# A change to a kernel

A Trainium2 kernel in raw Bass. Each change is traced through the code before it is run; then its result is given, and at the end why.

## The inputs

The reference program's inputs, by name, type and shape:

~~~text
L0_attn_inputs: float32 [8, 2048, 512]
L0_attn_W_rkv: float32 [512, 1536]
L0_attn_b_rkv: float32 [1536]
L0_attn_W_o: float32 [512, 512]
L0_attn_b_o: float32 [512]
L0_attn_nu_log: float32 [512]
L0_attn_gamma_log: float32 [512]
L0_ffn_W_r: float32 [512, 512]
L0_ffn_W_k: float32 [512, 512]
L0_ffn_W_v: float32 [512, 512]
L0_ffn_mu_r: float32 [512]
L0_ffn_mu_k: float32 [512]
~~~

## The kernel

This version passes the check below. Parts that the changes do not touch are left out, as marked.

~~~python
import math
from contextlib import ExitStack
import concourse.bass as bass
from concourse import mybir
F32 = mybir.dt.float32
F32R = mybir.dt.float32r
ALU = mybir.AluOpType
ACT = mybir.ActivationFunctionType
P = 128
H = 512
NC = H // P
TB = 512
NT = TB // P
HALF = TB // 2
# ... lines 15 to 17 left out
EPS_DEN = 1e-6
class Step:
# ... lines 20 to 24 left out
    def exists(self):
        return self.batch is not None or 0 <= self.s < self.blocks
    def first_of_batch(self):
        return self.s % self.per_batch == 0
    def first(self):
        return self.batch is None and self.s == 0
    def second(self):
        return self.batch is None and self.s == 1
    def last(self):
        return self.batch is None and self.s == self.blocks - 1
    def in_finale(self):
        return self.batch is None and self.s >= self.blocks - 2
    def block(self):
        return self.s if self.batch is None else self.batch * self.per_batch + self.s
    def count(self, per_step, n):
        if self.batch is None:
            v = per_step * self.s + n
            return v if v > 0 else None
        return self.batch * (per_step * self.per_batch) + (per_step * self.s + n)
def wait(eng, sem, value):
    if value is not None:
        eng.wait_ge(sem, value)
# ... lines 47 to 53 stand in the diff
FINALE = [(name, back, first + i, bank + i) for name, back, first, n, bank in [
    ("WO", 1, 0, 4, 0), ("T", 1, 0, 4, 0), ("K", 1, 0, 4, 0), ("WO", 0, 0, 4, 4), ("R", 1, 0, 2, 0), ("V", 1, 0, 2, 2),
    ("T", 0, 0, 4, 4), ("R", 1, 2, 2, 0), ("V", 1, 2, 2, 2), ("K", 0, 0, 4, 4), ("R", 0, 0, 4, 0), ("V", 0, 0, 4, 4)]
    for i in range(n)]
def slot_of(name, index):
    return SLOTS.index((name, index))
def finale_of(s, name, index):
    back = s.blocks - 1 - s.s
    return [n for n, use in enumerate(FINALE) if use[:3] == (name, back, index)][0]
def program(nc, xT, x, w_rkv, w_o, w_r, w_k, w_v, b_rkv, b_o, nu_log, gamma_log, mu_r, mu_k, out, seq):
    tokens = x.shape[0]
    blocks = tokens // TB
    per_batch = seq // TB
    batches = blocks // per_batch
    assert len(SLOTS) % NBANK == 0 and (3 * NC) % NBANK == 0 and per_batch % 2 == 0
    x_rows = x.rearrange("(n p) h -> n p h", p=P)
    out_rows = out.rearrange("(n p) h -> n p h", p=P)
    with ExitStack() as ctx:
        def sb(name, shape, dt=F32):
            return ctx.enter_context(nc.sbuf_tensor(name, shape, dt))
        def sem(name):
            return ctx.enter_context(nc.semaphore(name))
# ... lines 76 to 83 left out
        wo_hi, wo_lo, wo_f = split("wo", [P, NC, H])
# ... lines 85 to 87 left out
        x_hi, x_lo, x_f = split("x", [P, NC, TB])
        att_hi_at = nc.sbuf_base
        att_hi, att_lo, att_f = split("att", [P, NC, TB])
        xk_hi, xk_lo, xk_f = split("xk", [P, NC, TB])
# ... lines 92 to 97 left out
        z_last = nc.alloc_sbuf_tensor_at("z_last", [P, NC, TB], F32, offset=att_hi_at)
# ... lines 99 to 101 left out
        x_first_low = nc.alloc_sbuf_tensor_at("x_first_low", [P, NC, TB], F32R, offset=z_at)
        t = sb("t", [P, HT, H])
        gate = sb("gate", [P, 2, TB])
        key = sb("key", [P, 2, TB])
        kv = sb("kv", [P, TB])
        u2 = sb("u2", [P, TB])
        zT = sb("zT", [P, NC, TB + 1])
        bo = sb("bo", [P, H])
        ident = sb("ident", [P, P])
        carry = sb("carry", [P, 2, NC])
# ... lines 112 to 117 left out
        gamma = sb("gamma", [P, NC])
# ... lines 119 to 128 left out
        bankA = [ctx.enter_context(nc.psum_tensor(f"bankA{i}", [P, TB], F32)) for i in range(NBANK)]
        bankB = [ctx.enter_context(nc.psum_tensor(f"bankB{i}", [P, 512], F32)) for i in range(NBANK)]
        def psum_of(s, name, index):
            if s.in_finale():
                bank = FINALE[finale_of(s, name, index)][3]
                return bankB[bank] if bank < NBANK else bankA[bank - NBANK]
            return bankB[slot_of(name, index) % NBANK]
        def inputs(s):
            return (xk_hi, x_first_low, xk_f) if s.first() else (x_hi, x_lo, x_f)
        def mixed_gate(s, half):
            return (xr_last_hi, xr_last_lo, xr_last_f) if s.last() and half else (xr_hi, xr_lo, xr_f)
        def mixed(s):
            return (x_hi, x_lo, x_f) if s.last() else (xk_hi, xk_lo, xk_f)
        def gate_rows(s, tile):
            return att_f[:, tile] if s.last() else t[:, tile % HT]
        def z_rows(s, tile):
            return z_last[:, :, tile * P:(tile + 1) * P] if s.last() else z[:, tile]
        def result_rows(s, tile):
            return att_f[:, tile] if s.last() else z[:, tile]
        def like_z(s, rows):
            return rows.rearrange("p (c n) -> p c n", c=NC) if s.last() else rows
        wA_loaded = [sem(f"wA_loaded{i}") for i in range(6)]
        wA_hi_made = [sem(f"wA_hi_made{i}") for i in range(6)]
        wA_lo_made = [sem(f"wA_lo_made{c}") for c in range(NC)]
        w_loaded = [sem(f"w_loaded{i}") for i in range(4)]
        w_hi_made = [sem(f"w_hi_made{i}") for i in range(4)]
        w_lo_made = [sem(f"w_lo_made{i}") for i in range(4)]
        wv_halved = sem("wv_halved")
        s_small, s_bo = sem("vectors_loaded"), sem("bo_loaded")
        s_const = sem("constants_made")
        s_actc = sem("act_constants")
        s_dvec = sem("dve_constants")
        s_id = sem("identity_made")
        s_col0 = sem("previous_column")
        k_ready, v_ready, r_ready = sem("k_ready"), sem("v_ready"), sem("r_ready")
        last_gated, last_sum, last_stats = sem("last_gated"), sem("last_sum"), sem("last_stats")
        last_mean, last_var, last_rstd, last_out = sem("last_mean"), sem("last_var"), sem("last_rstd"), sem("last_out")
        ready = {n: sem(n + "_ready") for n in ("WO", "T", "R", "K", "V")}
        x_first = [sem(f"x_first{c}") for c in range(NC)]
        x_loaded = [sem(f"x_loaded{c}") for c in range(NC)]
        y_loaded = [sem(f"y_loaded{i}") for i in range(HT)]
        stored = [sem(f"stored{i}") for i in range(NT)]
        x_hi_made, x_lo_made, x_first_lo = sem("x_hi_made"), sem("x_lo_made"), sem("x_first_lo")
        att_hi_made, att_lo_made = sem("att_hi_made"), sem("att_lo_made")
        xk_hi_made, xk_lo_made = sem("xk_hi_made"), sem("xk_lo_made")
        xr_hi_made, xr_lo_made = sem("xr_hi_made"), sem("xr_lo_made")
        ka_hi_made, ka_lo_made = sem("ka_hi_made"), sem("ka_lo_made")
        key_exp, gate_exp, gate_plus1 = sem("key_exp"), sem("gate_exp"), sem("gate_plus1")
        kv_made, u2_scanned, u2_saved, den_made = sem("kv_made"), sem("u2_scanned"), sem("u2_saved"), sem("den_made")
        scale_made, rec_made = sem("scale_made"), sem("rec_made")
        u1_scanned, u1_saved, num_made, att_made = sem("u1_scanned"), sem("u1_saved"), sem("num_made"), sem("att_made")
        sum_begun, z_made = sem("sum_begun"), sem("z_made")
        zeroed = sem("zeroed")
        columns_written = sem("columns_written")
        ln_stats = [sem(f"ln{i}_stats") for i in (1, 2)]
        ln_mean = [sem(f"ln{i}_mean") for i in (1, 2)]
        ln_var = [sem(f"ln{i}_var") for i in (1, 2)]
        ln_rstd = [sem(f"ln{i}_rstd") for i in (1, 2)]
        ln_negated = [sem(f"ln{i}_negated") for i in (1, 2)]
        ln_shift = [sem(f"ln{i}_shift") for i in (1, 2)]
        zT_copied, xk_scaled, xr_scaled = sem("zT_copied"), sem("xk_scaled"), sem("xr_scaled")
        xk_made, xr_made = sem("xk_made"), sem("xr_made")
        tanh_made, relu_made, sq_made = sem("tanh_made"), sem("relu_made"), sem("sq_made")
        o_made, y2_made, out_made = sem("o_made"), sem("y2_made"), sem("out_made")
        taken = {"V": o_made, "WO": z_made, "T": zT_copied, "R": tanh_made, "K": relu_made}
        def bank_free(eng, s, name, index):
            if s.in_finale():
                n = finale_of(s, name, index)
                bank = FINALE[n][3]
                users = [use for use in FINALE[:n] if use[3] == bank]
                if users:
                    what, back, i, _ = users[-1]
                    wait(eng, taken[what], Step(per_batch, s=blocks - 1 - back, blocks=blocks).count(NT, i + 1))
                elif bank < NBANK:
                    what, i = SLOTS[len(SLOTS) - NBANK + bank]
                    wait(eng, taken[what], Step(per_batch, s=blocks - 3, blocks=blocks).count(NT, i + 1))
                else:
                    group = 2 * NBANK + bank - NBANK
                    wait(eng, (key_exp, gate_exp, kv_made)[group % 3], s.count(NC, group // 3 + 1))
# ... lines 208 to 210 left out
            wait(eng, taken[what], (s if n >= 0 else s.back(1)).count(NT, i + 1))
        pieces = [(0, slice(which, which + 1)) for which in ORDER] + [(c, slice(0, 3)) for c in range(1, NC)]
        w_A = [(wrkv_hi[:, c, n], wrkv_lo[:, c, n], wrkv_f[:, c, n], w_rkv[:, c, n]) for c, n in pieces]
        w_rest = [(wo_hi[:], wo_lo[:], wo_f[:], w_o), (wr_hi[:], wr_lo[:], wr_f[:], w_r),
                  (wk_hi[:], wk_lo[:], wk_f[:], w_k), (wv_hi[:], wv_lo[:], wv_f[:], w_v)]
        W_WO, W_R, W_K, W_V = range(4)
# ... lines 217 to 227 left out
        def _(sp):
# ... lines 229 to 240 left out
            def load_weight(i):
                if i == W_WO:
                    sp.dma_start(bo[:], b_o).then_inc(s_bo, 16)
                load(w_rest[i], w_loaded[i])
            def store(s, half):
                for tile in range(HT * half, HT * half + HT):
                    if not s.last() or tile < NT - 1:
# ... lines 248 to 251 left out
            def load_rows(s, half):
                for i in range(HT):
                    tile = HT * half + i
                    wait(sp, sum_begun, s.count(NT, tile - 1))
# ... lines 256 to 261 left out
            def first_block(s):
                load_first(s)
                load_weight(W_WO)
# ... lines 265 to 286 left out
                store(s, 1)
            steps(sp, first_block, step, finale)
            for tile in range(NT):
                sp.wait_ge(stored[tile], 16 * blocks)
        @block.gpsimd
        def _(pool):
            pool.memset(zT[:, :, 0:1], 0.0).then_inc(s_col0, 1)
            pool.memset(zero[:], 0.0).then_inc(s_const, 1)
            pool.memset(half_pow[:], -0.5).then_inc(s_const, 1)
            pool.memset(eps_ln[:], EPS_LN).then_inc(s_const, 1)
            pool.memset(ident[:], 0.0).then_inc(s_id, 1)
            pool.wait_ge(s_id, 1)
            pool.affine_select(out=ident[:], in_=ident[:], compare_op=ALU.not_equal, fill=1.0,
                               base=0, pattern=[[-1, P]], channel_multiplier=1).then_inc(s_id, 1)
            def weight_A_low(c, place):
                which = ORDER[place]
                pool.wait_ge(wA_hi_made[place if c == 0 else 2 + c], 1)
                if c in EXACT:
                    pool.wait_ge((k_ready, v_ready, r_ready)[which], c + 1)
                pool.tensor_tensor(wrkv_lo[:, c, which], wrkv_f[:, c, which], wrkv_hi[:, c, which], ALU.subtract)\
                    .then_inc(wA_lo_made[c], 1)
            def weight_low(i, c):
                hi, lo, value, _ = w_rest[i]
                pool.wait_ge(w_hi_made[i], 1)
                pool.tensor_tensor(lo[:, c], value[:, c], hi[:, c], ALU.subtract).then_inc(w_lo_made[i], 1)
            def x_low(s, c):
                pool.wait_ge(x_hi_made, s.count(NC, c + 1))
                hi, lo, value = inputs(s)
                pool.tensor_tensor(lo[:, c], value[:, c], hi[:, c], ALU.subtract).then_inc(x_lo_made, 1)
            def att(s, c):
                pool.wait_ge(num_made, s.count(NC, c + 1))
                pool.wait_ge(rec_made, s.count(NC, c + 1))
                pool.tensor_tensor(att_f[:, c], att_f[:, c], gate[:, c % 2], ALU.mult).then_inc(att_made, 1)
            def att_low(s, c):
                pool.wait_ge(att_hi_made, s.count(NC, c + 1))
                pool.tensor_tensor(att_lo[:, c], att_f[:, c], att_hi[:, c], ALU.subtract).then_inc(att_lo_made, 1)
            def inverse_std(s, which, half):
                tiles = slice(HT * half, HT * half + HT)
                n = HT
                pool.wait_ge(ln_mean[which], s.count(NT, HT * half + HT))
                pool.tensor_tensor(ve[:, which, tiles], mv[:, which, tiles, 1], eps_ln[:, 0:n], ALU.add)\
                    .then_inc(ln_var[which], 1)
                pool.tensor_tensor(shift[:, which, tiles], zero[:, 0:n, 0], mv[:, which, tiles, 0], ALU.subtract)\
                    .then_inc(ln_negated[which], 1)
                pool.wait_ge(ln_var[which], s.count(NH, half + 1))
                pool.tensor_tensor(rstd[:, which, tiles], ve[:, which, tiles], half_pow[:, 0:n], ALU.pow)\
                    .then_inc(ln_rstd[which], 1)
                pool.wait_ge(ln_negated[which], s.count(NH, half + 1))
                pool.wait_ge(ln_rstd[which], s.count(NH, half + 1))
                pool.tensor_tensor(shift[:, which, tiles], shift[:, which, tiles], rstd[:, which, tiles], ALU.mult)\
                    .then_inc(ln_shift[which], 1)
            def mixed_keys_low(s):
                for c in range(NC):
                    pool.wait_ge(xk_hi_made, s.count(NC, c + 1))
                    hi, lo, value = mixed(s)
                    pool.tensor_tensor(lo[:, c], value[:, c], hi[:, c], ALU.subtract).then_inc(xk_lo_made, 1)
            def mixed_gate_low(s, half):
                pool.wait_ge(xr_hi_made, s.count(NH, half + 1))
                hi, lo, value = mixed_gate(s, half)
                pool.tensor_tensor(lo[:], value[:], hi[:], ALU.subtract).then_inc(xr_lo_made, 1)
            def tile_factors(s, tile):
                one = slice(tile, tile + 1)
                pool.wait_ge(ln_mean[1], s.count(NT, tile + 1))
                pool.tensor_tensor(ve[:, 1, one], mv[:, 1, one, 1], eps_ln[:, 0:1], ALU.add).then_inc(ln_var[1], 1)
                pool.tensor_tensor(shift[:, 1, one], zero[:, 0:1, 0], mv[:, 1, one, 0], ALU.subtract)\
                    .then_inc(ln_negated[1], 1)
                pool.wait_ge(ln_var[1], s.count(NH, tile + 1))
                pool.tensor_tensor(rstd[:, 1, one], ve[:, 1, one], half_pow[:, 0:1], ALU.pow).then_inc(ln_rstd[1], 1)
                pool.wait_ge(ln_negated[1], s.count(NH, tile + 1))
                pool.wait_ge(ln_rstd[1], s.count(NH, tile + 1))
                pool.tensor_tensor(shift[:, 1, one], shift[:, 1, one], rstd[:, 1, one], ALU.mult).then_inc(ln_shift[1], 1)
            def last_factor(s):
                tile = NT - 1
                pool.wait_ge(last_var, 1)
                pool.tensor_tensor(rstd[:, 1, tile:NT], ve[:, 1, tile:NT], half_pow[:, 0:1], ALU.pow)\
                    .then_inc(last_rstd, 1)
            def tile_residual(s, tile):
                pool.wait_ge(o_made, s.count(NT, tile + 1))
                pool.tensor_tensor(like_z(s, result_rows(s, tile)), like_z(s, gate_rows(s, tile)), z_rows(s, tile),
                                   ALU.add).then_inc(y2_made, 1)
            def residual(s, half):
                for tile in range(HT * half, HT * half + HT):
                    tile_residual(s, tile)
            def first_block(s):
                weight_A_low(1, 0)
                weight_A_low(1, 1)
                weight_A_low(1, 2)
                weight_A_low(2, 0)
                weight_A_low(2, 1)
                weight_A_low(2, 2)
                att(s, 0)
                for c in range(NC):
                    weight_low(W_WO, c)
                att(s, 1)
                att_low(s, 0)
                for c in range(NC):
                    x_low(s.back(-1), c)
                att(s, 2)
                att_low(s, 1)
                att_low(s, 2)
                att(s, 3)
                att_low(s, 3)
                weight_A_low(3, 0)
                weight_A_low(3, 1)
                weight_A_low(3, 2)
            def step(s):
                s1, s2 = s.back(1), s.back(2)
                if s2.exists():
                    residual(s2, 1)
                    inverse_std(s2, 1, 1)
                inverse_std(s1, 0, 0)
                inverse_std(s1, 0, 1)
                if s1.first():
                    for c in range(NC):
                        weight_low(W_R, c)
                att(s, 0)
                if s1.first():
                    for c in range(NC):
                        weight_low(W_K, c)
                mixed_keys_low(s1)
                att(s, 1)
                att_low(s, 0)
                mixed_gate_low(s1, 0)
                att(s, 2)
                mixed_gate_low(s1, 1)
                if s1.first():
                    for c in range(NC):
                        weight_low(W_V, c)
                att_low(s, 1)
                residual(s1, 0)
                att_low(s, 2)
                inverse_std(s1, 1, 0)
                att(s, 3)
                att_low(s, 3)
            def finale(s):
                s1, s2 = s.back(1), s.back(2)
# ... lines 423 to 429 left out
                att_low(s, 0)
                mixed_gate_low(s1, 0)
                att(s, 2)
                att_low(s, 1)
                att_low(s, 2)
                att(s, 3)
                att_low(s, 3)
# ... lines 437 to 452 left out
        def _(act):
            def x_high(s, c):
                if s.first():
# ... lines 456 to 469 left out
                    act.dma_start(vecs[:, i], v).then_inc(s_small, 16)
            def weight_A_high(i):
                hi, _, value, _ = w_A[i]
                act.wait_ge(wA_loaded[i], 16)
                act.activation(hi, value, ACT.Copy).then_inc(wA_hi_made[i], 1)
            def weight_high(i):
                hi, _, value, _ = w_rest[i]
                act.wait_ge(w_loaded[i], 16)
                if i == W_V:
                    act.activation(value, value, ACT.Copy, scale=GATE_SCALE).then_inc(wv_halved, 1)
                    act.wait_ge(wv_halved, 1)
                act.activation(hi, value, ACT.Copy).then_inc(w_hi_made[i], 1)
            def decay():
                act.wait_ge(s_small, 80)
                act.activation(nu[:], vecs[:, 0], ACT.Exp).then_inc(s_actc, 1)
                act.wait_ge(s_actc, 1)
                act.activation(lam[:], nu[:], ACT.Exp, scale=-1.0).then_inc(s_actc, 1)
            def gamma_exp():
                act.wait_ge(s_dvec, 1)
                act.activation(gamma[:], ngsum[:], ACT.Exp).then_inc(s_actc, 1)
            def exp_key(s, c):
# ... lines 491 to 497 stand in the diff
                act.wait_ge(r_ready, s.count(NC, c + 1))
                if s.first() and c == 0:
                    act.wait_ge(s_dvec, 3)
                wait(act, att_made, s.count(NC, c - 1))
                act.activation(gate[:, c % 2], bankA[(3 * c + 1) % NBANK][:], ACT.Exp, bias=neg_br[:, c:c + 1],
                               scale=-1.0).then_inc(gate_exp, 1)
                act.wait_ge(gate_exp, s.count(NC, c + 1))
                act.activation(gate[:, c % 2], gate[:, c % 2], ACT.Copy, bias=1.0).then_inc(gate_plus1, 1)
            def att_high(s, c):
                act.wait_ge(att_made, s.count(NC, c + 1))
                act.activation(att_hi[:, c], att_f[:, c], ACT.Copy).then_inc(att_hi_made, 1)
            def copy_zT(s):
                act.wait_ge(s_col0, s.count(1, 1))
                for c in range(NC):
                    act.wait_ge(ready["T"], s.count(NT, c + 1))
                    act.activation(zT[:, c, 1:TB + 1], psum_of(s, "T", c)[:], ACT.Copy).then_inc(zT_copied, 1)
            def previous_keys(s):
                if s.last() or s.first():
                    act.wait_ge(v_ready, s.count(NC, NC))
                else:
                    wait(act, ready["V"], s.count(NT, 0))
                _, _, value = mixed(s)
                for c in range(NC):
                    act.wait_ge(zT_copied, s.count(NC, c + 1))
                    act.activation(value[:, c], zT[:, c, 0:TB], ACT.Copy, scale=om_mu[:, 1, c:c + 1])\
                        .then_inc(xk_scaled, 1)
            def previous_gate(s, half):
                act.wait_ge(zT_copied, s.count(NC, NC))
                if not (s.last() and half):
                    wait(act, ready["R"], s.count(NT, HT * half))
# ... lines 528 to 531 left out
            def normalise_sum(s, half):
                act.wait_ge(ln_shift[0], s.count(NH, half + 1))
                for tile in range(HT * half, HT * half + HT):
                    if not s.last():
                        wait(act, stored[tile], s.back(1).count(16, 16))
                    act.activation(z_rows(s, tile), like_z(s, psum_of(s, "WO", tile)[:]), ACT.Identity,
# ... lines 538 to 557 left out
            def last_column(s):
# ... lines 559 to 562 left out
                else:
                    act.activation(zT[:, :, 0:1], zT[:, :, TB:TB + 1], ACT.Copy).then_inc(s_col0, 1)
            def tanh(s, half):
                for tile in range(HT * half, HT * half + HT):
                    act.wait_ge(ready["R"], s.count(NT, tile + 1))
                    if s.last():
                        act.wait_ge(ready["WO"], s.count(NT, NT))
                    else:
                        wait(act, y2_made, s.count(NT, tile - 1))
                    act.activation(gate_rows(s, tile), psum_of(s, "R", tile)[:], ACT.Tanh, scale=0.5)\
                        .then_inc(tanh_made, 1)
            def key_square(s, d):
                if s.last():
                    wait(act, ready["V"], s.back(1).count(NT, NT))
                    act.wait_ge(ready["K"], s.count(NT, d + 1))
                else:
                    act.wait_ge(ready["K"], s.count(NT, NT))
# ... lines 580 to 584 left out
            def first_block(s):
# ... lines 586 to 599 left out
                weight_high(W_WO)
# ... lines 601 to 701 left out
        def _(dve):
            def weight_A_low(c, place):
                which = ORDER[place]
                dve.wait_ge(wA_hi_made[place if c == 0 else 2 + c], 1)
                if c in EXACT:
                    dve.wait_ge((k_ready, v_ready, r_ready)[which], c + 1)
                dve.tensor_tensor(wrkv_lo[:, c, which], wrkv_f[:, c, which], wrkv_hi[:, c, which], ALU.subtract)\
                    .then_inc(wA_lo_made[c], 1)
            def x_low(s, c):
                dve.wait_ge(x_hi_made, s.count(NC, c + 1))
                hi, lo, value = inputs(s)
                dve.tensor_tensor(lo[:, c], value[:, c], hi[:, c], ALU.subtract)\
                    .then_inc(x_first_lo if s.first() else x_lo_made, 1)
            def zero_operand():
                dve.memset(x_hi[:, 0].bitcast(F32), 0.0).then_inc(zeroed, 1)
            def constants():
                dve.wait_ge(s_small, 80)
                dve.tensor_tensor(ngsum[:], vecs[:, 0], vecs[:, 1], ALU.add).then_inc(s_dvec, 1)
                dve.tensor_scalar(neg_br[:], b_sb[:, 2], -1.0, None, ALU.mult).then_inc(s_dvec, 1)
                dve.tensor_scalar(om_mu[:], vecs[:, 2:4], -1.0, 1.0, ALU.mult, ALU.add).then_inc(s_dvec, 1)
            def gamma_minus1():
                dve.wait_ge(s_actc, 3)
                dve.tensor_scalar(gamma[:], gamma[:], -1.0, None, ALU.add).then_inc(s_dvec, 1)
                dve.wait_ge(s_dvec, 4)
            def state(s, which, c):
                return 0.0 if s.first_of_batch() else carry[:, which, c:c + 1]
# ... lines 728 to 752 stand in the diff
                dve.wait_ge(kv_made, s.count(NC, c + 1))
                wait(dve, u1_saved, s.count(NC, c))
                dve.tensor_tensor_scan(att_f[:, c], lam_c, kv[:], state(s, 0, c), ALU.mult, ALU.add)\
                    .then_inc(u1_scanned, 1)
                dve.wait_ge(u1_scanned, s.count(NC, c + 1))
                dve.tensor_copy(carry[:, 0, c:c + 1], att_f[:, c, TB - 1:TB]).then_inc(u1_saved, 1)
                dve.wait_ge(u1_saved, s.count(NC, c + 1))
                dve.scalar_tensor_tensor(out=att_f[:, c], in0=kv[:], scalar=gamma[:, c:c + 1], in1=att_f[:, c],
                                         op0=ALU.mult, op1=ALU.add).then_inc(num_made, 1)
            def statistics(s, which, half, rows, made):
                tiles = range(HT * half, HT * half + HT)
                for tile in tiles:
                    dve.wait_ge(made, s.count(NT, tile + 1))
                    dve.bn_stats(st[:, which, tile], rows(s, tile)).then_inc(ln_stats[which], 1)
                dve.wait_ge(ln_stats[which], s.count(NT, tiles.stop))
                dve.memset(held[:], 0.0)
                for tile in tiles:
                    dve.bn_aggr(mv[:, which, tile], st[:, which, tile]).then_inc(ln_mean[which], 1)
            def begin_sum(s, half):
                for tile in range(HT * half, HT * half + HT):
                    dve.wait_ge(y_loaded[tile % HT], s.count(32, 16 * (tile // HT) + 16))
                    if s.first() and tile == 0:
                        dve.wait_ge(s_bo, 16)
                    bank_free(dve, s, "WO", tile)
                    if s.first():
                        dve.wait_ge(columns_written, WARM)
                    dve.tensor_tensor(psum_of(s, "WO", tile)[:], y[:, tile % HT], bo[:], ALU.add).then_inc(sum_begun, 1)
            def sum_rows(s, tile):
                return psum_of(s, "WO", tile)[:]
            def mix_keys(s):
                _, _, value = mixed(s)
                for c in range(NC):
                    dve.wait_ge(xk_scaled, s.count(NC, c + 1))
                    dve.scalar_tensor_tensor(out=value[:, c], in0=zT[:, c, 1:TB + 1], scalar=vecs[:, 3, c:c + 1],
                                             in1=value[:, c], op0=ALU.mult, op1=ALU.add).then_inc(xk_made, 1)
            def mix_gate(s, half):
                _, _, value = mixed_gate(s, half)
                for c in range(NC):
                    dve.wait_ge(xr_scaled, s.count(NH * NC, NC * half + c + 1))
                    dve.scalar_tensor_tensor(out=value[:, c], in0=zT[:, c, HALF * half + 1:HALF * half + HALF + 1],
                                             scalar=vecs[:, 2, c:c + 1], in1=value[:, c], op0=ALU.mult, op1=ALU.add)\
                        .then_inc(xr_made, 1)
            def key_low(s, d):
                dve.wait_ge(sq_made, s.count(NT, d + 1))
                dve.tensor_tensor(ka_lo[:, d], ka_f[:, d], ka_hi[:, d], ALU.subtract).then_inc(ka_lo_made, 1)
            def last_rows(s):
                tile = NT - 1
                rows = gate_rows(s, tile)
                dve.wait_ge(ready["V"], s.count(NT, NT))
                dve.wait_ge(tanh_made, s.count(NT, NT))
                dve.scalar_tensor_tensor(out=rows, in0=rows, scalar=1.0, in1=psum_of(s, "V", tile)[:],
                                         op0=ALU.add, op1=ALU.mult).then_inc(last_gated, 1)
                dve.wait_ge(last_gated, 1)
                dve.tensor_tensor(like_z(s, rows), like_z(s, rows), z_rows(s, tile), ALU.add).then_inc(last_sum, 1)
# ... lines 807 to 811 left out
                dve.tensor_scalar(ve[:, 1, tile:NT], mv[:, 1, tile:NT, 1], EPS_LN, None, ALU.add).then_inc(last_var, 1)
                dve.wait_ge(last_rstd, 1)
                dve.tensor_scalar(rows, rows, mv[:, 1, tile, 0:1], rstd[:, 1, tile:NT], ALU.subtract, ALU.mult)\
                    .then_inc(last_out, 1)
            def tile_gated(s, tile):
                rows = gate_rows(s, tile)
                dve.wait_ge(ready["V"], s.count(NT, tile + 1))
                dve.wait_ge(tanh_made, s.count(NT, tile + 1))
                dve.scalar_tensor_tensor(out=rows, in0=rows, scalar=1.0, in1=psum_of(s, "V", tile)[:],
                                         op0=ALU.add, op1=ALU.mult).then_inc(o_made, 1)
            def tile_statistics(s, tile):
                dve.wait_ge(y2_made, s.count(NT, tile + 1))
                dve.bn_stats(st[:, 1, tile], result_rows(s, tile)).then_inc(ln_stats[1], 1)
                dve.wait_ge(ln_stats[1], s.count(NT, tile + 1))
                dve.bn_aggr(mv[:, 1, tile], st[:, 1, tile]).then_inc(ln_mean[1], 1)
            def gated_values(s, half):
                for tile in range(HT * half, HT * half + HT):
                    dve.wait_ge(ready["V"], s.count(NT, tile + 1))
                    dve.wait_ge(tanh_made, s.count(NT, tile + 1))
                    rows = gate_rows(s, tile)
                    dve.scalar_tensor_tensor(out=rows, in0=rows, scalar=1.0, in1=psum_of(s, "V", tile)[:],
# ... lines 833 to 852 stand in the diff
                if s2.exists():
                    gated_values(s2, 1)
# ... lines 855 to 870 stand in the diff
                key_low(s1, 2)
# ... lines 872 to 877 stand in the diff
                    x_low(s.back(-1), c)
                numerator(s, 3)
            def finale(s):
                s1, s2 = s.back(1), s.back(2)
                gated_values(s2, 1)
# ... lines 883 to 899 stand in the diff
                key_low(s1, 0)
                key_low(s1, 1)
                key_low(s1, 2)
                key_low(s1, 3)
                statistics(s, 0, 0, sum_rows, ready["WO"])
                mix_gate(s1, 1)
                statistics(s, 0, 1, sum_rows, ready["WO"])
                gated_values(s1, 0)
                statistics(s1, 1, 0, result_rows, y2_made)
                mix_keys(s)
                mix_gate(s, 0)
                gated_values(s1, 1)
                statistics(s1, 1, 1, result_rows, y2_made)
                key_low(s, 0)
                key_low(s, 1)
                mix_gate(s, 1)
                key_low(s, 2)
                key_low(s, 3)
                tile_gated(s, 0)
                tile_statistics(s, 0)
                tile_gated(s, 1)
# ... lines 921 to 926 left out
        def _(pe):
            def project(s, c, place):
# ... lines 929 to 933 left out
                wait(pe, (key_exp, gate_exp, kv_made)[m % 3], of.count(NC, m // 3 + 1))
                bank = bankA[n % NBANK]
                hi, lo, value = inputs(s)
                if s.first() and c in EXACT:
                    pe.wait_ge(wA_loaded[place if c == 0 else 2 + c], 16)
                elif s.first() or s.second() and c in EXACT:
                    pe.wait_ge(wA_lo_made[c], place + 1)
                for h in range(NC):
                    w_hi, w_lo, w_f = wrkv_hi[:, c, which, h], wrkv_lo[:, c, which, h], wrkv_f[:, c, which, h]
                    if s.first() and n == 0:
                        pe.wait_ge(x_first[h], 16)
                    elif s.first() and c not in EXACT and place == 0:
                        pe.wait_ge(x_first_lo, h + 1)
                    elif n == 0:
                        pe.wait_ge(x_lo_made, s.count(NC, h + 1 - NC))
                    if s.first() and c in EXACT:
                        last = pe.matmul(bank[:], w_f, value[:, h], start=(h == 0), stop=(h == NC - 1))
                    else:
                        pe.matmul(bank[:], w_hi, hi[:, h], start=(h == 0), stop=False)
                        pe.matmul(bank[:], w_hi, lo[:, h], start=False, stop=False)
                        last = pe.matmul(bank[:], w_lo, hi[:, h], start=False, stop=(h == NC - 1))
                last.then_inc((k_ready, v_ready, r_ready)[which], 1)
            def write_columns():
                pe.wait_ge(zeroed, 1)
                for i in range(WARM):
                    pe.matmul(bankB[i % NBANK][:], x_hi[:, 0, 0:P], x_hi[:, 0], start=True, stop=True)\
                        .then_inc(columns_written, 1)
            def rows_product(s, name, index, a_hi, a_lo, tokens_at, w_hi, w_lo, begun=False):
                bank = psum_of(s, name, index)
                for c in range(NC):
                    hi, lo = a_hi[:, c, tokens_at:tokens_at + P], a_lo[:, c, tokens_at:tokens_at + P]
                    pe.matmul(bank[:], hi, w_hi[:, c], start=(c == 0 and not begun), stop=False, skip_group_check=begun)
                    pe.matmul(bank[:], hi, w_lo[:, c], start=False, stop=False, skip_group_check=begun)
                    last = pe.matmul(bank[:], lo, w_hi[:, c], start=False, stop=(c == NC - 1), skip_group_check=begun)
                last.then_inc(ready[name], 1)
            def attention_out(s, half):
                for tile in range(HT * half, HT * half + HT):
                    pe.wait_ge(sum_begun, s.count(NT, tile + 1))
                    if tile == 0:
                        pe.wait_ge(att_lo_made, s.count(NC, NC))
                    if s.first():
                        pe.wait_ge(w_lo_made[W_WO], NC)
                    rows_product(s, "WO", tile, att_hi, att_lo, tile * P, wo_hi, wo_lo, begun=True)
            def transposes(s):
                pe.wait_ge(z_made, s.count(NT, NT))
                if s.first():
                    pe.wait_ge(s_id, 2)
                for c in range(NC):
                    bank_free(pe, s, "T", c)
                    for tile in range(NT):
                        rows = z_last[:, c, tile * P:(tile + 1) * P] if s.last() else z[:, tile, c * P:(c + 1) * P]
                        last = pe.transpose(psum_of(s, "T", c)[:, tile * P:(tile + 1) * P], rows, ident[:])
                    last.then_inc(ready["T"], 1)
            def receptance(s, half):
                hi, lo, _ = mixed_gate(s, half)
                for i in range(HT):
                    bank_free(pe, s, "R", HT * half + i)
                    pe.wait_ge(xr_lo_made, s.count(NH, half + 1))
                    if s.first():
                        pe.wait_ge(w_lo_made[W_R], NC)
                    rows_product(s, "R", HT * half + i, hi, lo, i * P, wr_hi, wr_lo)
            def keys(s):
                if s.first():
                    pe.wait_ge(w_lo_made[W_K], NC)
                for d in range(NC):
                    bank_free(pe, s, "K", d)
                    bank, cols = psum_of(s, "K", d), slice(d * P, (d + 1) * P)
                    hi, lo, _ = mixed(s)
                    for c in range(NC):
                        if d == 0:
                            pe.wait_ge(xk_lo_made, s.count(NC, c + 1))
                        pe.matmul(bank[:], wk_hi[:, c, cols], hi[:, c], start=(c == 0), stop=False)
                        pe.matmul(bank[:], wk_hi[:, c, cols], lo[:, c], start=False, stop=False)
                        last = pe.matmul(bank[:], wk_lo[:, c, cols], hi[:, c], start=False, stop=(c == NC - 1))
                    last.then_inc(ready["K"], 1)
            def values(s, half):
                for i in range(HT):
# ... lines 1011 to 1013 left out
                    if s.first():
                        pe.wait_ge(w_lo_made[W_V], NC)
# ... lines 1016 to 1074 left out
def kernel(**inputs):
# ... lines 1076 to 1082 left out
    xT = rows.reshape(tokens // TB, TB, NC, P).transpose(0, 3, 2, 1)
# ... lines 1084 to 1111 left out
~~~

## The check

Each version is built for the chip and then run in the instruction-level simulator with its race detector on. The run must end, and the outputs must be finite and agree with the reference within bounds. A version can fail by a data race, a semaphore race, a deadlock, NaN or inf, wrong values, a read of memory that it has not written, or a refusal by the build. The simulator fills memory that was never written with NaN and refuses most reads of bytes that still belong to an earlier tile.

## Change 1, to the kernel above

~~~diff
--- before.py
+++ after.py
@@ -47,7 +47,7 @@
 OTHERS = [("WO", 0, 4), ("T", 0, 4), ("K", 0, 4), ("R", 0, 2), ("V", 0, 2), ("R", 2, 2), ("V", 2, 2)]
 SLOTS = [(name, first + i) for name, first, n in OTHERS for i in range(n)]
 NBANK = 4
-EXACT = (0, 3)
+EXACT = (3,)
 WARM = 7
 KEY, VALUE, GATE = range(3)
 ORDER = (KEY, GATE, VALUE)
@@ -491,7 +491,8 @@
                 act.wait_ge(k_ready, s.count(NC, c + 1))
                 if s.first() and c == 0:
                     act.wait_ge(s_small, 80)
-                wait(act, scale_made, s.count(NC, c - 1))
+                wait(act, den_made, s.count(NC, c - 1))
+                wait(act, kv_made, s.count(NC, c - 1))
                 act.activation(key[:, c % 2], bankA[(3 * c) % NBANK][:], ACT.Exp, bias=b_sb[:, 0, c:c + 1])\
                     .then_inc(key_exp, 1)
             def exp_gate(s, c):
@@ -728,25 +729,26 @@
             def denominator(s, c):
                 lam_c = lam[:, c:c + 1].to_broadcast([P, TB])
                 dve.wait_ge(key_exp, s.count(NC, c + 1))
-                wait(dve, u2_saved, s.count(NC, c))
-                wait(dve, den_made, s.count(NC, c))
+                wait(dve, scale_made, s.count(NC, c))
                 dve.tensor_tensor_scan(u2[:], lam_c, key[:, c % 2], state(s, 1, c), ALU.mult, ALU.add)\
                     .then_inc(u2_scanned, 1)
+                dve.wait_ge(u2_scanned, s.count(NC, c + 1))
+                dve.tensor_copy(carry[:, 1, c:c + 1], u2[:, TB - 1:TB]).then_inc(u2_saved, 1)
+                dve.wait_ge(u2_saved, s.count(NC, c + 1))
+                dve.scalar_tensor_tensor(out=u2[:], in0=key[:, c % 2], scalar=gamma[:, c:c + 1], in1=u2[:],
+                                         op0=ALU.mult, op1=ALU.add).then_inc(den_made, 1)
+                dve.wait_ge(den_made, s.count(NC, c + 1))
+                dve.wait_ge(gate_plus1, s.count(NC, c + 1))
+                dve.scalar_tensor_tensor(out=gate[:, c % 2], in0=u2[:], scalar=EPS_DEN, in1=gate[:, c % 2],
+                                         op0=ALU.add, op1=ALU.mult).then_inc(scale_made, 1)
+                dve.wait_ge(scale_made, s.count(NC, c + 1))
+                dve.reciprocal(gate[:, c % 2], gate[:, c % 2]).then_inc(rec_made, 1)
+            def product(s, c):
                 dve.wait_ge(v_ready, s.count(NC, c + 1))
+                dve.wait_ge(key_exp, s.count(NC, c + 1))
                 wait(dve, num_made, s.count(NC, c))
                 dve.scalar_tensor_tensor(out=kv[:], in0=bankA[(3 * c + 2) % NBANK][:], scalar=b_sb[:, 1, c:c + 1],
                                          in1=key[:, c % 2], op0=ALU.add, op1=ALU.mult).then_inc(kv_made, 1)
-                dve.wait_ge(u2_scanned, s.count(NC, c + 1))
-                dve.tensor_copy(carry[:, 1, c:c + 1], u2[:, TB - 1:TB]).then_inc(u2_saved, 1)
-                dve.wait_ge(kv_made, s.count(NC, c + 1))
-                dve.scalar_tensor_tensor(out=key[:, c % 2], in0=key[:, c % 2], scalar=gamma[:, c:c + 1], in1=u2[:],
-                                         op0=ALU.mult, op1=ALU.add).then_inc(den_made, 1)
-                dve.wait_ge(den_made, s.count(NC, c + 1))
-                dve.wait_ge(gate_plus1, s.count(NC, c + 1))
-                dve.scalar_tensor_tensor(out=gate[:, c % 2], in0=key[:, c % 2], scalar=EPS_DEN, in1=gate[:, c % 2],
-                                         op0=ALU.add, op1=ALU.mult).then_inc(scale_made, 1)
-                dve.wait_ge(scale_made, s.count(NC, c + 1))
-                dve.reciprocal(gate[:, c % 2], gate[:, c % 2]).then_inc(rec_made, 1)
             def numerator(s, c):
                 lam_c = lam[:, c:c + 1].to_broadcast([P, TB])
                 wait(dve, ready["WO"], s.back(1).count(NT, NT))
@@ -833,20 +835,24 @@
                                              op0=ALU.add, op1=ALU.mult).then_inc(o_made, 1)
             def first_block(s):
                 zero_operand()
+                weight_A_low(0, 0)
                 for c in range(NC):
                     x_low(s, c)
+                weight_A_low(0, 1)
+                weight_A_low(0, 2)
                 constants()
                 gamma_minus1()
                 denominator(s, 0)
+                product(s, 0)
                 numerator(s, 0)
                 denominator(s, 1)
+                product(s, 1)
                 numerator(s, 1)
-                weight_A_low(0, 0)
-                weight_A_low(0, 1)
-                weight_A_low(0, 2)
                 denominator(s, 2)
+                product(s, 2)
                 numerator(s, 2)
                 denominator(s, 3)
+                product(s, 3)
                 numerator(s, 3)
             def step(s):
                 s1, s2 = s.back(1), s.back(2)
@@ -855,16 +861,19 @@
                 begin_sum(s1, 0)
                 begin_sum(s1, 1)
                 denominator(s, 0)
+                product(s, 0)
                 if s2.exists():
                     statistics(s2, 1, 1, result_rows, y2_made)
                 statistics(s1, 0, 0, sum_rows, ready["WO"])
                 statistics(s1, 0, 1, sum_rows, ready["WO"])
                 numerator(s, 0)
                 denominator(s, 1)
+                product(s, 1)
                 mix_keys(s1)
                 mix_gate(s1, 0)
                 numerator(s, 1)
                 denominator(s, 2)
+                product(s, 2)
                 key_low(s1, 0)
                 numerator(s, 2)
                 key_low(s1, 1)
@@ -872,6 +881,7 @@
                 key_low(s1, 3)
                 mix_gate(s1, 1)
                 denominator(s, 3)
+                product(s, 3)
                 gated_values(s1, 0)
                 statistics(s1, 1, 0, result_rows, y2_made)
                 for c in range(NC):
@@ -883,17 +893,21 @@
                 begin_sum(s1, 0)
                 begin_sum(s1, 1)
                 denominator(s, 0)
+                product(s, 0)
                 statistics(s2, 1, 1, result_rows, y2_made)
                 statistics(s1, 0, 0, sum_rows, ready["WO"])
                 statistics(s1, 0, 1, sum_rows, ready["WO"])
                 numerator(s, 0)
                 denominator(s, 1)
+                product(s, 1)
                 mix_keys(s1)
                 mix_gate(s1, 0)
                 numerator(s, 1)
                 denominator(s, 2)
+                product(s, 2)
                 numerator(s, 2)
                 denominator(s, 3)
+                product(s, 3)
                 numerator(s, 3)
                 begin_sum(s, 0)
                 begin_sum(s, 1)
~~~

### Trace

1. The diff, hunk by hunk.
 - `EXACT` goes from `(0, 3)` to `(3,)`. It is read in `project` and in both `weight_A_low` helpers.
 - `exp_key`: the wait on `scale_made` at c-1 becomes waits on `den_made` and `kv_made` at c-1. Buffer `key[:, c % 2]`.
 - `denominator`/`product`: the `kv` product moves to its own function. The denominator is now built in `u2`, not in `key`. Semaphores: `u2_scanned`, `u2_saved`, `den_made`, `scale_made`, `rec_made`, `kv_made`.
 - DVE `first_block`: `weight_A_low(0, 0)` moves before the `x_low` loop, places 1 and 2 come right after it, and `product` calls are added.
 - DVE `step` and `finale`: `product(s, c)` is added after each `denominator(s, c)`.

2. `key` reuse. `key[:, 0]` of c=0 is read by the scan, by the `den_made` instruction and by the `kv_made` instruction. At c=2 of block 0, `exp_key` waits `den_made >= 1` and `kv_made >= 1`. The scan is covered, since `u2_scanned` is waited before the den instruction. At c=0 of block 1 the count is 4+(-1)=3, so c=2 of block 0 is finished, and that was the last use of slot 0. The old `scale_made` wait covered a read of `key` by the scale instruction, which now reads `u2`. The reuse is ordered.

3. `u2` reuse. Scan c waits `scale_made >= 4s+c`. Is the carry copy of the previous chunk finished? The line `dve.wait_ge(u2_saved, s.count(NC, c + 1))` stands before the den instruction, and scale follows den. All readers of the old `u2` are closed by it. The carry column that the scan reads, `carry[:, 1, c]`, was saved a block earlier under the same chain. The in-place write `out=u2[:]` with `in1=u2[:]` has one access pattern for input and output, as the old code had for `key`.

4. `kv` reuse. `product` waits `num_made >= 4s+c`. The numerator's scan was already waited through `u1_scanned`, so both readers of the old `kv` are done. It also waits `v_ready` and `key_exp`. `numerator` waits `kv_made`. `gamma` is now first read in den of chunk 0, after `gamma_minus1` has waited `s_dvec >= 4`. These reads are all ordered.

5. Can the later `kv` deadlock? `denominator(s, 0)` waits `gate_plus1`, which needs `r_ready`. Groups run KEY, GATE, VALUE, so the gate group does not need `kv_made` of its own chunk. The key bank of c=2 is (3·2)%4=2, the bank of value c=0, and it waits `kv_made >= 1`. `exp_gate(1)` needs `r_ready >= 2`, whose bank is 0; that bank needs only `key_exp`. For c=1 in the numbering of `psum`, value uses 5%4=1, freed by `gate_exp`. No cycle shows among the printed lines.

6. Now `project` in block 0, c=0, place 0. With 0 outside `EXACT`, the branch `elif s.first() or s.second() and c in EXACT` gives `pe.wait_ge(wA_lo_made[0], 1)`. The definition of `n` is in a left-out part, but `bank = bankA[n % NBANK]` and `if s.first() and n == 0: pe.wait_ge(x_first[h], 16)` make it the group number, 0 for this first group.

7. Which wait does each h take? The chain tests `s.first() and n == 0` first, so h=0..3 wait only `x_first[h] >= 16`, the load of `xk_f`. The branch with `x_first_lo` is an `elif` and is skipped. Before the change this was enough, because chunk 0 ran `pe.matmul(bank[:], w_f, value[:, h])` on the raw values. Now the `else` arm runs and reads `hi[:, h]` and `lo[:, h]`, which `inputs` gives as `xk_hi` and `x_first_low`.

8. Who writes `x_first_low[:, h]`? DVE `x_low(s, h)` does, incrementing `x_first_lo`. Does the `wA_lo_made[0] >= 1` wait cover it? DVE order in `first_block` is now `zero_operand()`, `weight_A_low(0, 0)`, then `x_low(s, 0..3)`. The increment to 1 comes before every `x_low`. So PE may pass after place 0's weights and read `lo[:, 0]` while DVE has not started or is still writing it. Nothing printed orders the four pairs. The overview in the Trainium skill says the engines run in parallel and synchronise only through semaphores, so the unsynchronised read is a real hazard.

9. Could the earlier PE work order it? `write_columns` waits only `zeroed`, which is set before `weight_A_low(0, 0)`. It gives nothing. Place 1 waits `wA_lo_made[0] >= 2`. Its instruction is issued after the four `x_low`, and the skill's PSUM page calls the VectorE queue strict FIFO, so the gap is mainly in place 0. `xk_hi` depends on where ACT runs `x_high`, which is left out.

10. The weight side. `weight_A_low(0, 0)` on DVE waits `wA_hi_made[0]`. If the left-out ACT `first_block` put `weight_A_high(0)` after `exp_key(s, 0)`, then ACT would wait for `k_ready`, PE for `wA_lo_made[0]` and DVE for ACT: a hang. Those lines are not printed and the verdict cannot rest on them. The dropped `k_ready` guard in `weight_A_low` is legitimate for c=0, since PE no longer reads `wrkv_f` there. Block 1 needs no new wait on it, as PE passed `wA_lo_made[0] >= 3` in block 0.

11. Weighing. The `key`, `u2` and `kv` rework is closed by its waits. The missing `x_first_lo` wait in the very first projection is certain from the printed lines: four unordered write/read pairs on `x_first_low`. The same bytes would also be unwritten if read early, which could show as an unwritten read, but the unordered pair is the fault itself and the race detector is on. A hang is the second possibility, through unseen ACT order. The expectation is a data race between PE's chunk 0 key matmul and DVE's `x_low`.

Verdict before the run: it fails with a data race (chance of passing: 4 in 100).

### Result

The version failed with a data race.

~~~text
RaceCondition: Single-core race (core 0)
READ(xk_hi) without proper synchronization with prior op WRITE(xk_hi) which is Activation instruction #8, but this READ is only synchronized with Activation instructions through #7.
Prior Instruction I-1225 : ACT Activation wait:S[x_first0]>=16 out=[dt.float32r@xk_hi_set:[[2048, 128], [1, 512]]] in=[dt.float32@xk_f_set:[[2048, 128], [1, 512]], 0, 1, 0] func=ActivationFunctionType.Copy  update:S[x_hi_made]++1
Current Instruction I-4252 :  PE Matmult wait:S[x_first0]>=16 out=[dt.float32@bankA0_set:[[512, 128], [1, 512]]] in=[dt.float32r@xk_hi_set:[[2048, 128], [1, 512]], dt.float32r@wrkv_hi_set:[[6144, 128], [1, 128]]] start_tensor_calc=True stop_tensor_calc=False tile_size=(128, 128) tile_position=(0, 0) 
~~~

## Trying a fix

Steps 7 and 8 found it. The current instruction I-4252 is chunk 0's first key matmul at h=0, holding only `x_first0`; it reads `xk_hi`, written by Activation #8 (I-1225), the half left open in step 9. Waiting `x_first_lo` covers hi and lo, since `x_low` waits `x_hi_made`.

~~~diff
--- before.py
+++ after.py
@@ -955,5 +955,5 @@
                 for h in range(NC):
                     w_hi, w_lo, w_f = wrkv_hi[:, c, which, h], wrkv_lo[:, c, which, h], wrkv_f[:, c, which, h]
-                    if s.first() and n == 0:
+                    if s.first() and n == 0 and c in EXACT:
                         pe.wait_ge(x_first[h], 16)
                     elif s.first() and c not in EXACT and place == 0:
~~~

Chunk 0 now falls to the `x_first_lo` branch and waits h+1 for each h, as chunk 1 already did; places 1 and 2 follow it on PE. The loads of `xk_f` stay ordered for chunk 3 through `x_first_lo`, `x_hi_made` and, by the message, ACT's `x_first` wait. The remaining risk is a hang if the left-out ACT order puts `weight_A_high(1)` or `weight_A_high(2)` behind `gamma_exp` or `exp_key`; that is judged less likely. Chance of passing: 80 in 100.

The patched version passed the check.

The pass confirms the cause and the branch edit for chunk 0, and that the left-out ACT order brings no hang, the guess the forecast flagged; it was not run on a chip. "by the message, ACT's `x_first` wait" goes too far: the message prints `x_first0` alone, and for h=1 to 3 the wait rests on left-out lines of `x_high`. The feared hang behind `exp_key` would have needed c=1 or later: c=0 waits only for loads and `k_ready >= 1`, which place 0 gives without `weight_A_high(1)` or `weight_A_high(2)`. The patch cures the fault, keeps the whole change and leaves the `x_first` arm dead while `EXACT` is `(3,)`.

## Why change 1 failed

A wait orders a read only behind what had been finished before its increment, so operands made by another engine need a wait that follows their maker, directly or through another engine's wait; a wait on the load of their source is not enough. The rule is in the code and in the detector's message; the overview page says that engines are ordered only through semaphores. A chip could multiply stale `xk_hi` bytes.

Before the change, `EXACT = (0, 3)` protected these lines: chunk 0 read `w_f` and `value`, for which the loads were enough.

The trace in hindsight. The forecast was right. Steps 7 and 8 decided it: the branch order leaves only `x_first[h]` before operands that other engines now make.

Step 11 is off in the pair: "a data race between PE's chunk 0 key matmul and DVE's `x_low`"; the message names ACT's write of `xk_hi`, the operand of the first matmul. The same wait was missing for both; the `x_first_low` pair was not reported or run separately.

Step 9 left `xk_hi` open because ACT's order is not printed; the result settles it as unordered at h=0, the pair it reports. Step 10's possible hang rested on left-out ACT lines, and the patched version ran to its end with the three `weight_A_low(0, ...)` calls where the change put them. It also keeps the `key`, `u2` and `kv` rework of steps 2 to 5 unchanged, and no fault was reported there.

To carry over. When a constant moves a group from raw operands to derived ones, follow the whole if/elif wait chain for that group and check that the branch taken, or an earlier wait on the same engine, follows the makers of the derived operands, not only the load of their source.
